# A change to a kernel

A Trainium2 kernel in raw Bass. Each change is traced through the code before it is run; then its result is given, and at the end why.

## The kernel

This version passes the check below. Parts that the changes do not touch are left out, as marked.

~~~python
from contextlib import ExitStack
import numpy as np
import concourse.bass as bass
from concourse import mybir
F32 = mybir.dt.float32
F32R = mybir.dt.float32r
I32 = mybir.dt.int32
ALU = mybir.AluOpType
ACT = mybir.ActivationFunctionType
AX = mybir.AxisListType
P = 128
BIG = -1.0e30
EPS = 1e-5
TABLE = 7
Z_X, Z_Y, CENTRE, MINUS_R, IS_PREFIX, IS_POSTFIX, IS_CLOZE = range(7)
def wait_past(eng, sem, count):
    if isinstance(count, int) and count <= 0:
        return
    eng.wait_ge(sem, count)
class Chain:
    def __init__(self, sem, per_batch):
        self.sem, self.per_batch, self.n, self.base = sem, per_batch, 0, 0
    def start(self, batch):
        self.n, self.base = 0, batch * self.per_batch
    def mark(self, ins):
        ins.then_inc(self.sem, 1)
        self.n += 1
        return self.n
    def wait(self, eng, n=None):
        eng.wait_ge(self.sem, self.base + (self.n if n is None else n))
    def end(self):
        assert self.n == self.per_batch, (self.n, self.per_batch)
def build(nc, x, condB_zX, condB_zY, condB_zR, itok_B_0_2, itok_B_0_7, itok_B_0_6,
          L1_W1, L1_b1, L1_v, L2_w, L2_b, L3_dw, L3_db, L3_uw, L3_ub, L3_g, L3_b, out):
    B, S, D = x.shape
    A = L1_W1.shape[1]
    NJ = S // P
    KD = D // P
    NC = NJ // 2
# ... lines 40 to 42 left out
    NB = NJ * NJ
    MASK = P + NB + NJ
    YB, XB, TB, OB = 3, 3, 2, 4
    with ExitStack() as ctx:
        def sb(name, shape, dt=F32):
            return ctx.enter_context(nc.sbuf_tensor(name, shape, dt))
        def ps(name, cols):
            return ctx.enter_context(nc.psum_tensor(name, [P, cols], F32))
        def sem(name):
            return ctx.enter_context(nc.semaphore(name))
# ... lines 53 to 56 left out
        ones = sb("ones", [P, P])
# ... lines 58 to 60 left out
        w1 = sb("w1", [P, KD, A])
        minus_half = sb("minus_half", [P, 1])
        raw3 = sb("raw3", [P, 3, B])
        iota_i = sb("iota_i", [P, NJ], I32)
        tok_i = sb("tok_i", [P, B], I32)
        tok_f = sb("tok_f", [P, B])
        table = sb("table", [P, TABLE, B])
        xn = sb("xn", [P, 2, 2, D + 2])
# ... lines 69 to 86 stand in the diff
        wd = sb("wd", [P, KD, P])
        vh = sb("vh", [P, KD, P], F32R)
        vl = sb("vl", [P, KD, P], F32R)
        wu = sb("wu", [P, D])
        wuh = sb("wuh", [P, D], F32R)
        wul = sb("wul", [P, D], F32R)
        b_col = sb("b_col", [P, KD])
# ... lines 94 to 108 stand in the diff
        ve = sb("ve", [P, TB])
# ... lines 110 to 118 stand in the diff
            return small[:, off[0] - n:off[0]]
        MI = cols(NJ)
        MDIAG, MCAR, M, NEGM = cols(NJ), cols(NJ), cols(NJ), cols(NJ)
        KM = cols(NB)
        ARG = cols(2 * NJ + NB)
        EX = cols(2 * NJ + NB)
        E_ROW, KAP, ALH = EX[:, 0:NJ], EX[:, NJ:NJ + NB], EX[:, NJ + NB:]
        ZD, CC, ZT, RZ, AL = cols(NJ), cols((KD + 1) * NJ), cols(NJ), cols(NJ), cols(NJ)
# ... lines 127 to 140 left out
        x1t_ready = sem("x1t_ready")
        h_ps = sem("h_ps")
        th_ready = sem("th_ready")
        sc_ps = sem("sc_ps")
        sn_ps = sem("sn_ps")
        sb_read = sem("sb_read")
# ... lines 147 to 150 left out
        g_ps = sem("g_ps")
        cc_ready = sem("cc_ready")
# ... lines 153 to 156 left out
        alb_ready = sem("alb_ready")
        pt_ready = sem("pt_ready")
        p_mm = sem("p_mm")
        x2s = sem("x2s")
        x2h_ready = sem("x2h_ready")
# ... lines 162 to 165 left out
        vl_ready = sem("vl_ready")
        bz_ps = sem("bz_ps")
        bz_ready = sem("bz_ready")
        wt_ps = sem("wt_ps")
        wth_ready = sem("wth_ready")
        wtl_ready = sem("wtl_ready")
        wuh_ready = sem("wuh_ready")
        wul_ready = sem("wul_ready")
        row_sum_ready = sem("row_sum_ready")
        bias_h = sem("bias_h")
        bias_ready = sem("bias_ready")
        g_ready = sem("g_ready")
        z_ps = sem("z_ps")
        zf_ready = sem("zf_ready")
        zl_ready = sem("zl_ready")
        y_ps = sem("y_ps")
# ... lines 182 to 187 left out
        dve_front = sem("dve_front")
# ... lines 189 to 192 left out
        stored = [sem(f"stored{i}") for i in range(OB)]
        CREDIT = NJ
        CONST_DMAS, CONST_MADE = 7, 4
        X_DMAS = [6] + [3] * (NC - 2) + [6]
        def x_count(n, c):
            return n * 16 * sum(X_DMAS[c % 2::2]) + 16 * sum(X_DMAS[c % 2:c + 1:2])
        def before(t, ring):
            return t - ring if t >= ring else max(u for u in range(NJ) if u % ring == t % ring) - NJ
        def half(h):
# ... lines 202 to 207 stand in the diff
            def col(a):
                return a.rearrange("(p o) -> p o", o=1)
            def spread(a):
                return a.rearrange("(o b) -> o b", o=1).to_broadcast([P, B])
            def load_constants():
                sp.dma_start(w1[:, :, :], L1_W1.rearrange("(k p) a -> p k a", p=P)).then_inc(const_in, 16)
                sp.dma_start(b1_col[:, :], col(L1_b1)).then_inc(const_in, 16)
                sp.dma_start(v_col[:, :], col(L1_v)).then_inc(const_in, 16)
                for q, z in enumerate((condB_zX, condB_zY, condB_zR)):
                    sp.dma_start(raw3[:, q, :], spread(z)).then_inc(const_in, 16)
                sp.dma_start(tok_i[:, :], spread(itok_B_0_2)).then_inc(const_in, 16)
            def load_x(n, c):
                sl, r0, size = c % 2, c * 2 * P, 2 * P
                wait_past(sp, l0_done, NC * n + c - 1)
                def get(dst, lo, hi):
# ... lines 223 to 227 left out
                    sp.dma_start(dst, src).then_inc(x_loaded[sl], 16)
# ... lines 229 to 244 left out
            def token(tok, n, count):
                return sp.value_load(tok.rearrange("(o b) -> o b", o=1)[:, bass.ds(n, 1)],
                                     min_val=0, max_val=count - 1)
            def load_weights(n):
                subject = token(itok_B_0_7, n, NSUB)
                profile = token(itok_B_0_6, n, NPROF)
                wait_past(sp, wt_ps, 2 * n)
                wait_past(sp, bz_ps, n)
                sp.dma_start(wn[:, :, :], L2_w[bass.ds(subject, 1), :, :].rearrange(
                    "s (k p) h -> p (s k) h", p=P)).then_inc(wt_loaded, 16)
                sp.dma_start(wd[:, :, :], L3_dw[bass.ds(profile, 1), :, :].rearrange(
                    "s (k p) h -> p (s k) h", p=P)).then_inc(wt_loaded, 16)
                sp.dma_start(b_col[:, :], L2_b[bass.ds(subject, 1), :].rearrange(
                    "s (k p) -> p (s k)", p=P), allow_slow_non_contiguous=True).then_inc(wt_loaded, 16)
# ... lines 259 to 265 stand in the diff
                wait_past(sp, wul_ready, n)
                wait_past(sp, g_ready, n)
                sp.dma_start(wu[:, :], L3_uw[bass.ds(profile, 1), :, :].rearrange("s p h -> p (s h)")
                             ).then_inc(up_loaded, 16)
                sp.dma_start(g_in[:, :], L3_g[bass.ds(profile, 1), :].to_broadcast([P, D])
                             ).then_inc(up_loaded, 16)
            def front(n):
# ... lines 273 to 278 left out
            front(0)
            with sp.Fori(1, B) as n:
                front(n)
        @block.gpsimd
        def _(pool):
# ... lines 284 to 288 left out
            def constants():
# ... lines 290 to 305 left out
                pool.memset(count[2], float(S - 1)).then_inc(const_made, 1)
                link(pool.memset(ones[:, :], 1.0))
# ... lines 308 to 312 left out
                pool.tensor_scalar(v_rep[:, :], ones[:, :], v_col[:, 0:1], 0.0, ALU.mult,
                                   ALU.add).then_inc(const_made, 2)
            def neighbours(n, c):
                sl = c % 2
                pool.wait_ge(x_loaded[sl], x_count(n, c))
                pool.tensor_tensor(xu[:, sl, :, :], xu[:, sl, :, :], xd[:, sl, :, :],
                                   ALU.add).then_inc(pool_b, 1)
                pool.wait_ge(halo, NC * n + c + 1)
                pool.wait_ge(pool_b, NC * n + c + 1)
                pool.tensor_tensor(xd[:, sl, :, :], xn[:, sl, :, 0:D], xn[:, sl, :, 2:D + 2],
# ... lines 323 to 339 stand in the diff
                r = t % TB
# ... lines 341 to 351 stand in the diff
                if b is not None:
                    root(b, NJ - 1)
# ... lines 354 to 363 stand in the diff
            def split_product(dst, parts, first, last):
                for q, (lhs, rhs) in enumerate(parts):
                    ins = mm(dst, lhs, rhs, start=first and q == 0, stop=last and q == len(parts) - 1,
                             skip_group_check=True)
# ... lines 368 to 374 stand in the diff
                    for j in range(2):
# ... lines 376 to 386 stand in the diff
                for h in range(2):
# ... lines 388 to 394 stand in the diff
            def down_through_w(n):
                pe.wait_ge(wn_ready, n + 1)
                pe.wait_ge(th_ready, 2 * n + 2)
                for hb in range(KD):
                    for ob in range(KD):
# ... lines 400 to 423 stand in the diff
                        ins = pe.transpose(pair[:, o:o + P], wn[:, ob, blk(hb)], ident[:, :])
# ... lines 425 to 469 stand in the diff
                pe.wait_ge(x3_ready, NJ * b + t + 1)
                if t == 0:
                    pe.wait_ge(wul_ready, b + 1)
                if t % (NJ // 2) == 0:
                    pe.wait_ge(zl_ready, 2 * b + t // (NJ // 2) + 1)
                mm(y[:, :], bias_rows_on[:, :], bias[:, 1, :], start=False, stop=False, skip_group_check=True)
# ... lines 476 to 515 stand in the diff
                return act.activation(dst, src, ACT.Identity)
            def centre(n, c):
                sl = c % 2
                act.wait_ge(x_loaded[sl], x_count(n, c))
                copy(xn[:, sl, :, 0:D + 2:D + 1], xn[:, sl, :, 2:D:D - 3]).then_inc(halo, 1)
                act.wait_ge(cur_ready, n + 1)
                wait_past(act, p_mm, KD * n)
# ... lines 523 to 536 stand in the diff
                                   bias=b1_col[:, 0:1]).then_inc(th_ready, 1)
            def exps(n):
                act.wait_ge(arg_ready, n + 1)
                wait_past(act, g_ps, n)
                act.activation(EX, ARG, ACT.Exp).then_inc(ex_ready, 1)
                act.wait_ge(negm_ready, n + 1)
                for j in range(NJ):
                    ins = act.activation(pn[:, blk(j)], pn[:, blk(j)], ACT.Exp, bias=NEGM[:, j:j + 1],
                                         accum_out=ZD[:, j:j + 1])
                ins.then_inc(p_exp, 1)
            def round_v(n):
                act.wait_ge(v_ps, n + 1)
                wait_past(act, z_ps, 2 * n)
                copy(vh[:, :, :], pair_a[:, 0:KD * P].rearrange("p (k q) -> p k q", k=KD)
                     ).then_inc(vh_ready, 1)
# ... lines 552 to 575 stand in the diff
                    act.wait_ge(z_ps, 2 * n + h + 1)
                    act.activation(zf[:, half(h)], pair_a[:, half(h)], ACT.Relu,
                                   bias=bz[:, 0:1]).then_inc(zf_ready, 1)
                    act.activation(zh[:, half(h)], pair_a[:, half(h)], ACT.Relu,
                                   bias=bz[:, 0:1]).then_inc(zf_ready, 1)
            def keep_x3(b, t):
                act.wait_ge(y_ps, NJ * b + t + 1)
                act.wait_ge(fin_done, NJ * b + before(t, XB) + 1 + CREDIT)
                copy(x3[:, t % XB, :], ys[t % YB][:, :]).then_inc(x3_ready, 1)
            def store(b, t):
# ... lines 586 to 632 stand in the diff
            def make_table():
                made = [0]
                def link(ins):
# ... lines 636 to 642 left out
                link(dve.tensor_scalar(table[:, MINUS_R, :], zr, -1.0, None, ALU.mult))
                link(dve.tensor_scalar(table[:, IS_PREFIX, :], tok_f[:, :], 0.0, None, ALU.is_equal))
                link(dve.tensor_scalar(table[:, IS_POSTFIX, :], tok_f[:, :], 1.0, None, ALU.is_equal))
                centre, cloze = table[:, CENTRE, :], table[:, IS_CLOZE, :]
                link(dve.tensor_scalar(centre, zx, -2.0, 1.0, ALU.mult, ALU.add))
                link(dve.scalar_tensor_tensor(out=centre, in0=zy, scalar=-2.0, in1=centre,
                                              op0=ALU.mult, op1=ALU.add))
# ... lines 650 to 654 left out
            def take_scalars(n):
                front.start(n)
                wait_past(dve, c_done, NC * n)
# ... lines 658 to 662 left out
                for kind, col in ((1, IS_POSTFIX), (0, IS_PREFIX)):
                    front.wait(dve)
# ... lines 665 to 667 left out
            def diffuse(n, c):
                sl = c % 2
                o = x1[:, 2 * c:2 * c + 2, :]
                dve.wait_ge(c_done, NC * n + c + 1)
                front.mark(dve.tensor_tensor(o, o, xn[:, sl, :, 1:D + 1], ALU.mult))
                dve.wait_ge(pool_a, NC * n + c + 1)
                dve.wait_ge(pool_b, NC * n + c + 1)
                front.wait(dve)
                front.mark(dve.scalar_tensor_tensor(out=o, in0=xd[:, sl, :, :], scalar=cur[:, Z_X:Z_X + 1],
                                                    in1=o, op0=ALU.mult, op1=ALU.add))
                front.wait(dve)
                dve.scalar_tensor_tensor(out=o, in0=xu[:, sl, :, :], scalar=cur[:, Z_Y:Z_Y + 1],
                                         in1=o, op0=ALU.mult, op1=ALU.add).then_inc(l0_done, 1)
            def add_identity(n):
                dve.wait_ge(wt_loaded, 64 * n + 64)
                diagonal = wn[:, :, :].rearrange("p k h -> p (k h)")
                for k in range(KD):
                    d = diagonal[:, k * (D + P):k * (D + P) + P]
                    ins = dve.tensor_tensor(d, d, ident[:, :], ALU.add)
                ins.then_inc(wn_ready, 1)
            def maxima(n):
# ... lines 689 to 699 left out
                ins.then_inc(sb_read, 1)
                front.wait(dve)
                front.mark(dve.tensor_reduce(MDIAG, pn[:, :].rearrange("p (j l) -> p j l", l=P),
                                             AX.X, ALU.max))
                dve.wait_ge(sb_read, n + 1)
                mi_all = MI.rearrange("p (o i) -> p o i", o=1).to_broadcast([P, NJ, NJ])
                front.mark(dve.tensor_tensor(by_j(KM), by_j(mask[:, P:P + NB]), mi_all, ALU.add))
                front.wait(dve)
                front.mark(dve.tensor_reduce(MCAR, by_j(KM), AX.X, ALU.max))
                front.wait(dve)
                front.mark(dve.tensor_tensor(M, MDIAG, MCAR, ALU.max))
                front.wait(dve)
                wait_past(dve, p_exp, n)
                dve.tensor_scalar(NEGM, M, -1.0, None, ALU.mult).then_inc(negm_ready, 1)
                dve.wait_ge(sn_ps, n + 1)
                front.mark(dve.tensor_tensor(ARG[:, 0:NJ], SN, MI, ALU.subtract))
                mcar_all = MCAR.rearrange("p (j o) -> p j o", o=1).to_broadcast([P, NJ, NJ])
                front.mark(dve.tensor_tensor(by_j(ARG[:, NJ:NJ + NB]), by_j(KM), mcar_all, ALU.subtract))
                dve.tensor_tensor(ARG[:, NJ + NB:], MCAR, M, ALU.subtract).then_inc(arg_ready, 1)
            def rest_v(n):
                dve.wait_ge(vh_ready, n + 1)
                dve.tensor_tensor(vl[:, :, :], pair_a[:, 0:KD * P].rearrange("p (k q) -> p k q", k=KD),
                                  vh[:, :, :].bitcast(F32), ALU.subtract).then_inc(vl_ready, 1)
# ... lines 723 to 736 stand in the diff
                front.wait(dve)
                front.mark(dve.tensor_tensor(ZT2, ZT, ZD, ALU.add))
                front.wait(dve)
                front.mark(dve.tensor_tensor(ZT, ZT2, mask[:, P + NB:MASK], ALU.mult))
                front.wait(dve)
                front.mark(dve.reciprocal(RZ, ZT))
                front.wait(dve)
                wait_past(dve, al_ps, n)
                dve.tensor_tensor(AL, ALH, RZ, ALU.mult).then_inc(al_ready, 1)
                for j in range(NJ):
                    ins = dve.scalar_tensor_tensor(out=pn[:, blk(j)], in0=pn[:, blk(j)],
                                                   scalar=RZ[:, j:j + 1], in1=ident[:, :],
                                                   op0=ALU.mult, op1=ALU.add)
                ins.then_inc(pn_ready, 1)
# ... lines 751 to 760 stand in the diff
                dve.wait_ge(wuh_ready, n + 1)
                dve.tensor_tensor(wul[:, :], wu[:, :], wuh[:, :].bitcast(F32),
# ... lines 763 to 783 stand in the diff
                    dve.wait_ge(zf_ready, 4 * n + 2 * h + 2)
                    dve.tensor_tensor(zl[:, half(h)], zf[:, half(h)], zh[:, half(h)].bitcast(F32),
                                      ALU.subtract).then_inc(zl_ready, 1)
            def normalise(b, t):
                y, r = ys[t % YB], t % TB
# ... lines 789 to 791 left out
                back.mark(dve.bn_stats(stats[:, r, :], y[:, :]))
                if t == 0:
                    back.wait(dve)
                    dve.memset(carrier[:, :], 0.0)
                else:
                    finish(b, t - 1)
                back.mark(dve.bn_aggr(mv[:, r, :], stats[:, r, :]))
# ... lines 799 to 856 stand in the diff
def kernel(**inputs):
    import concourse.bacc as bacc
# ... lines 859 to 861 left out
    for name in _INS:
        a = np.ascontiguousarray(inputs[name])
        arrays[f"in_{name}"] = a
        args.append(nc.dram_tensor(f"in_{name}", a.shape, mybir.dt.from_np(a.dtype),
# ... lines 866 to 869 left out
~~~

## The check

Each version is built for the chip and then run in the instruction-level simulator with its race detector on. The run must end, and the outputs must be finite and agree with the reference within bounds. A version can fail by a data race, a semaphore race, a deadlock, NaN or inf, wrong values, a read of memory that it has not written, or a refusal by the build. The simulator fills memory that was never written with NaN and refuses most reads of bytes that still belong to an earlier tile.

## Change 1, to the kernel above

~~~diff
--- before.py
+++ after.py
@@ -69,18 +69,21 @@
         xu = sb("xu", [P, 2, 2, D])
         xd = sb("xd", [P, 2, 2, D])
         x1 = sb("x1", [P, NJ, D])
-        x1t = sb("x1t", [P, KD, S])
         cur = sb("cur", [P, TABLE])
         mask = sb("mask", [P, MASK])
-        th = sb("th", [P, S])
         pn = sb("pn", [P, S])
-        pt = sb("pt", [P, S])
+        th_pt = sb("th_pt", [P, NJ, P + 1])
+        th, pt = th_pt[:, :, :].rearrange("p j l -> p (j l)")[:, 0:S], th_pt
         alb = sb("alb", [P, S])
-        small = sb("small", [P, 512])
-        prod = sb("prod", [P, KD + 1, NJ, NJ])
+        small = sb("small", [P, 3 * P])
+        prod = sb("prod", [P, 2, NJ, NJ])
         x2f = sb("x2f", [P, 2, S])
-        x2h = sb("x2h", [P, KD, S], F32R)
-        x2l = sb("x2l", [P, KD, S], F32R)
+        x1t, x2h, x2l = [], [], []
+        for q in range(2):
+            with nc.sbuf_tensor(f"x1t{q}", [P, KD, S], F32) as a:
+                x1t.append(a)
+            x2l.append(sb(f"x2l{q}", [P, KD, S], F32R))
+            x2h.append(sb(f"x2h{q}", [P, KD, S], F32R))
         wn = sb("wn", [P, KD, D])
         wth = sb("wth", [P, KD, D], F32R)
         wtl = sb("wtl", [P, KD, D], F32R)
@@ -94,15 +97,13 @@
         bd_col = sb("bd_col", [P, 1])
         bz = sb("bz", [P, 1])
         rows = sb("rows", [P, 3, D])
-        row_sum = sb("row_sum", [P, 2, D])
         bias = sb("bias", [P, 2, D], F32R)
         g_in = sb("g_in", [P, D])
         g_row = sb("g_row", [P, D])
-        zf = sb("zf", [P, S])
+        zf = x2f[:, 0, :]
         zh = sb("zh", [P, S], F32R)
         zl = sb("zl", [P, S], F32R)
         x3 = sb("x3", [P, XB, D])
-        t1 = sb("t1", [P, TB, D])
         o_sb = sb("o_sb", [P, OB, D])
         stats = sb("stats", [P, TB, 6])
         mv = sb("mv", [P, TB, 2])
@@ -110,9 +111,16 @@
         rstd = sb("rstd", [P, TB])
         carrier = sb("carrier", [P, 1])
         ys = [ps(f"y{i}", D) for i in range(YB)]
-        pair_a, pair_b = ps("pair_a", S), ps("pair_b", S)
-        cbank = ps("cbank", 512)
-        SN, ZG, BZ = cbank[:, 0:NJ], 8, 64
+        NF = 5
+        front_ps = ctx.enter_context(nc.psum_tensor("front_ps", [P, NF, 512], F32))
+        pair_a = front_ps[:, 0:2, :].rearrange("p b n -> p (b n)")
+        pair_b = front_ps[:, 2:4, :].rearrange("p b n -> p (b n)")
+        cbank = front_ps[:, 4, :]
+        SN, ZG = cbank[:, 0:NJ], cbank[:, NJ:2 * NJ]
+        BZ = pair_a[:, 512:513]
+        GROUPS = ((0, 3), (3, 6), (6, 8))
+        GROUP_BANK = ((0, 1, 2), (3, 4, 2))
+        NG = len(GROUPS)
         off = [0]
         def cols(n):
             off[0] += n
@@ -202,6 +210,14 @@
             return slice(h * HALF, (h + 1) * HALF)
         def blk(j):
             return slice(j * P, (j + 1) * P)
+        DIFFUSE_AT = ((0, 1), (2,), (3,), (), (), (), (), ())
+        def run(eng, program):
+            program(None, 0, 0)
+            with eng.Fori(0, B - 2, 2) as i:
+                program(i, i + 1, 1)
+                program(i + 1, i + 2, 0)
+            program(B - 2, B - 1, 1)
+            program(B - 1, None, 0)
         block = ctx.enter_context(nc.Block())
         @block.sync
         def _(sp):
@@ -259,7 +275,7 @@
                 wait_past(sp, bz_ready, n)
                 sp.dma_start(bd_col[:, :], L3_db[bass.ds(profile, 1), :].rearrange("s p -> p s")
                              ).then_inc(wt_loaded, 16)
-                wait_past(sp, row_sum_ready, 2 * n)
+                wait_past(sp, bias_ready, n)
                 for q, (a, i) in enumerate(((L2_b, subject), (L3_b, profile), (L3_ub, profile))):
                     sp.dma_start(rows[:, q, :], a[bass.ds(i, 1), :].to_broadcast([P, D])
                                  ).then_inc(row_loaded, 16)
@@ -323,17 +339,16 @@
                                    ALU.add).then_inc(pool_a, 1)
             def sum_rows(n):
                 pool.wait_ge(row_loaded, 48 * n + 48)
-                wait_past(pool, bias_ready, n)
-                pool.tensor_tensor(row_sum[:, 0, :], rows[:, 0, :], rows[:, 1, :],
+                pool.tensor_tensor(rows[:, 0, :], rows[:, 0, :], rows[:, 1, :],
                                    ALU.add).then_inc(row_sum_ready, 1)
-                pool.tensor_tensor(row_sum[:, 1, :], rows[:, 2, :], rows[:, 1, :],
+                pool.tensor_tensor(rows[:, 2, :], rows[:, 2, :], rows[:, 1, :],
                                    ALU.subtract).then_inc(row_sum_ready, 1)
             def bias_rest(n):
                 wait_past(pool, rstd_ready, NJ * n)
                 pool.wait_ge(row_sum_ready, 2 * n + 2)
                 pool.wait_ge(bias_h, n + 1)
                 rest = bias[64:P, :, :]
-                pool.tensor_tensor(rest, row_sum[64:P, :, :], rest.bitcast(F32),
+                pool.tensor_tensor(rest, rows[64:P, 0:3:2, :], rest.bitcast(F32),
                                    ALU.subtract).then_inc(bias_ready, 1)
                 pool.wait_ge(bias_ready, n + 1)
             def root(b, t):
@@ -341,11 +356,12 @@
                 pool.wait_ge(ve_ready, NJ * b + t + 1)
                 pool.tensor_tensor(rstd[:, r:r + 1], ve[:, r:r + 1], minus_half[:, :],
                                    ALU.pow).then_inc(rstd_ready, 1)
-            def program(b, n):
+            def program(b, n, q):
                 for t in range(NJ):
-                    if n is not None and t < NC:
-                        neighbours(n, t)
-                    if n is not None and t == 5:
+                    if n is not None:
+                        for c in DIFFUSE_AT[t]:
+                            neighbours(n, c)
+                    if n is not None and t == 3:
                         sum_rows(n)
                     if b is not None and t >= 1:
                         root(b, t - 1)
@@ -354,10 +370,7 @@
                 if n is not None:
                     bias_rest(n)
             constants()
-            program(None, 0)
-            with pool.Fori(0, B - 1) as i:
-                program(i, i + 1)
-            program(B - 1, None)
+            run(pool, program)
         @block.tensor
         def _(pe):
             mm = pe.matmul
@@ -368,7 +381,7 @@
                 return ins
             def transpose_x1(n, c):
                 pe.wait_ge(l0_done, NC * n + c + 1)
-                wait_past(pe, *((zf_ready, 4 * n), (x2s, KD * n), (x1t_ready, NC * n + 1),
+                wait_past(pe, *((wtl_ready, 2 * n), (wtl_ready, 2 * n), (x1t_ready, NC * n + 1),
                                 (x1t_ready, NC * n + 2))[c])
                 pair = (pair_a, pair_b)[c % 2]
                 for k in range(KD):
@@ -376,11 +389,11 @@
                         ins = pe.transpose(pair[:, k * 2 * P + j * P:k * 2 * P + (j + 1) * P],
                                            x1[:, 2 * c + j, blk(k)], ident[:, :])
                 ins.then_inc(xt_ps, 1)
-            def score_hidden(n):
+            def score_hidden(n, q):
                 pe.wait_ge(x1t_ready, NC * n + NC)
                 for h in range(2):
                     for k in range(KD):
-                        ins = mm(pair_a[:, half(h)], w1[:, k, :], x1t[:, k, half(h)],
+                        ins = mm(pair_a[:, half(h)], w1[:, k, :], x1t[q][:, k, half(h)],
                                  start=k == 0, stop=k == KD - 1)
                     ins.then_inc(h_ps, 1)
             def scores(n):
@@ -388,7 +401,7 @@
                     pe.wait_ge(th_ready, 2 * n + h + 1)
                     mm(pair_b[:, half(h)], v_rep[:, :], th[:, half(h)], start=True, stop=True
                        ).then_inc(sc_ps, 1)
-                wait_past(pe, bz_ready, n)
+                wait_past(pe, x2s, KD * NG * n)
                 for j in range(NJ):
                     ins = mm(SN[:, j:j + 1], th[:, blk(j)], v_col[:, :], start=True, stop=True)
                 ins.then_inc(sn_ps, 1)
@@ -400,24 +413,15 @@
                         ins = mm(pair_a[:, blk(hb)], wn[:, ob, blk(hb)], wd[:, ob, :],
                                  start=ob == 0, stop=ob == KD - 1)
                 ins.then_inc(v_ps, 1)
+                for ob in range(KD):
+                    ins = mm(BZ, wd[:, ob, :], b_col[:, ob:ob + 1], start=ob == 0, stop=ob == KD - 1)
+                ins.then_inc(bz_ps, 1)
             def block_sums(n):
                 pe.wait_ge(ex_ready, n + 1)
-                mm(cbank[:, ZG:ZG + NJ], ones[:, :], E_ROW, start=True, stop=True)
-                for k in range(KD):
-                    for j in range(NJ):
-                        o = ZG + (k + 1) * NJ + j
-                        ins = mm(cbank[:, o:o + 1], x1[:, j, blk(k)], E_ROW[:, j:j + 1],
-                                 start=True, stop=True)
-                ins.then_inc(g_ps, 1)
-            def adapter_bias(n):
-                pe.wait_ge(cc_ready, n + 1)
-                for ob in range(KD):
-                    ins = mm(cbank[:, BZ:BZ + 1], wd[:, ob, :], b_col[:, ob:ob + 1],
-                             start=ob == 0, stop=ob == KD - 1)
-                ins.then_inc(bz_ps, 1)
+                mm(ZG, ones[:, :], E_ROW, start=True, stop=True).then_inc(g_ps, 1)
             def transpose_w(n, q):
-                pe.wait_ge(*((vl_ready, n + 1), (sb_read, n + 1))[q])
-                pair = (pair_a, pair_b)[q]
+                pe.wait_ge(*((x2s, KD * NG * (n + 1)), (zf_ready, 4 * n + 4))[q])
+                pair = (pair_b, pair_a)[q]
                 for hb in (2 * q, 2 * q + 1):
                     for ob in range(KD):
                         o = (hb % 2) * D + ob * P
@@ -425,45 +429,53 @@
                 ins.then_inc(wt_ps, 1)
             def transpose_p(n):
                 pe.wait_ge(pn_ready, n + 1)
-                pe.wait_ge(wtl_ready, 2 * n + 1)
+                pe.wait_ge(vl_ready, n + 1)
+                pe.wait_ge(bz_ready, n + 1)
                 for j in range(NJ):
                     ins = pe.transpose(pair_a[:, blk(j)], pn[:, blk(j)], ident[:, :])
                 ins.then_inc(pt_ps, 1)
             def transpose_alpha(n):
                 pe.wait_ge(al_ready, n + 1)
-                pe.wait_ge(wtl_ready, 2 * n + 2)
+                pe.wait_ge(sb_read, n + 1)
                 for j in range(NJ):
                     ins = pe.transpose(pair_b[:, blk(j)], AL[:, j:j + 1].to_broadcast([P, P]), ident[:, :])
                 ins.then_inc(al_ps, 1)
             def pool_own_block(n, k):
-                pe.wait_ge(*((pt_ready, n + 1), (alb_ready, n + 1), (x2s, KD * n + 1),
-                             (x2s, KD * n + 2))[k])
-                pair = (pair_a, pair_b)[k % 2]
-                for j in range(NJ):
-                    ins = mm(pair[:, blk(j)], x1[:, j, blk(k)], pt[:, blk(j)], start=True, stop=True)
+                for g, (j0, j1) in enumerate(GROUPS):
+                    last = [u for u in range(NG * k + g)
+                            if GROUP_BANK[u // NG % 2][u % NG] == GROUP_BANK[k % 2][g]]
+                    if last:
+                        pe.wait_ge(x2s, KD * NG * n + last[-1] + 1)
+                    else:
+                        pe.wait_ge(*((pt_ready, n + 1) if k == 0 and g < 2 else (alb_ready, n + 1)))
+                    for j in range(j0, j1):
+                        o = (j - j0) * (P + 1)
+                        ins = mm(front_ps[:, GROUP_BANK[k % 2][g], o:o + P + 1], x1[:, j, blk(k)],
+                                 pt[:, j, :], start=True, stop=True)
                 ins.then_inc(p_mm, 1)
-            def adapter_down(n):
-                pe.wait_ge(x2s, KD * n + 3)
+            def adapter_down(n, q):
+                pe.wait_ge(x2s, KD * NG * n + 2 * NG + 2)
                 pe.wait_ge(vl_ready, n + 1)
                 for h in range(2):
                     for k in range(KD):
                         if h == 0:
                             pe.wait_ge(x2l_ready, KD * n + k + 1)
                         ins = split_product(pair_a[:, half(h)], (
-                            (vh[:, k, :], x2h[:, k, half(h)]), (vl[:, k, :], x2h[:, k, half(h)]),
-                            (vh[:, k, :], x2l[:, k, half(h)])), k == 0, k == KD - 1)
+                            (vh[:, k, :], x2h[q][:, k, half(h)]), (vl[:, k, :], x2h[q][:, k, half(h)]),
+                            (vh[:, k, :], x2l[q][:, k, half(h)])), k == 0, k == KD - 1)
                     ins.then_inc(z_ps, 1)
-            def linear(b, t):
+            def linear(b, q, t):
                 y = ys[t % YB]
                 if t == 0:
                     pe.wait_ge(bias_ready, b + 1)
-                    pe.wait_ge(wtl_ready, 2 * b + 2)
                 pe.wait_ge(y_free, NJ * b + before(t, YB) + 1 + CREDIT)
                 mm(y[:, :], bias_rows_on[:, :], bias[:, 0, :], start=True, stop=False, skip_group_check=True)
                 for k in range(KD):
+                    if t == 0 and k % 2 == 0:
+                        pe.wait_ge(wtl_ready, 2 * b + k // 2 + 1)
                     ins = split_product(y[:, :], (
-                        (x2h[:, k, blk(t)], wth[:, k, :]), (x2h[:, k, blk(t)], wtl[:, k, :]),
-                        (x2l[:, k, blk(t)], wth[:, k, :])), False, k == KD - 1)
+                        (x2h[q][:, k, blk(t)], wth[:, k, :]), (x2h[q][:, k, blk(t)], wtl[:, k, :]),
+                        (x2l[q][:, k, blk(t)], wth[:, k, :])), False, k == KD - 1)
                 ins.then_inc(y_ps, 1)
             def adapter_up(b, t):
                 y = ys[t % YB]
@@ -476,40 +488,44 @@
                 ins = split_product(y[:, :], ((zh[:, blk(t)], wuh[:, :]), (zh[:, blk(t)], wul[:, :]),
                                               (zl[:, blk(t)], wuh[:, :])), False, True)
                 ins.then_inc(u_ps, 1)
-            def program(b, n):
+            def program(b, n, q):
                 for t in range(NJ):
                     if b is not None:
-                        linear(b, t)
+                        linear(b, 1 - q, t)
                     if n is not None:
-                        if 2 <= t <= 5:
-                            transpose_x1(n, t - 2)
-                        if t == 5:
-                            score_hidden(n)
-                        if t == 6:
+                        if t == 1:
+                            transpose_x1(n, 0)
+                            transpose_x1(n, 1)
+                        if t == 2:
+                            transpose_x1(n, 2)
+                        if t == 3:
+                            transpose_x1(n, 3)
+                            score_hidden(n, q)
+                        if t == 4:
                             scores(n)
                             down_through_w(n)
+                        if t == 5:
+                            block_sums(n)
+                        if t == 6:
+                            transpose_p(n)
+                            transpose_alpha(n)
+                            pool_own_block(n, 0)
+                            pool_own_block(n, 1)
                         if t == 7:
-                            block_sums(n)
+                            pool_own_block(n, 2)
+                            pool_own_block(n, 3)
                     if b is not None and t >= 1:
                         adapter_up(b, t - 1)
                 if n is not None:
                     transpose_w(n, 0)
-                    transpose_w(n, 1)
-                    adapter_bias(n)
                 if b is not None:
                     adapter_up(b, NJ - 1)
                 if n is not None:
-                    transpose_p(n)
-                    transpose_alpha(n)
-                    for k in range(KD):
-                        pool_own_block(n, k)
-                    adapter_down(n)
+                    adapter_down(n, q)
+                    transpose_w(n, 1)
             pe.wait_ge(const_made, CONST_MADE)
             pe.wait_ge(table_made, 1)
-            program(None, 0)
-            with pe.Fori(0, B - 1) as i:
-                program(i, i + 1)
-            program(B - 1, None)
+            run(pe, program)
         @block.scalar
         def _(act):
             def copy(dst, src):
@@ -523,14 +539,14 @@
                 act.activation(x1[:, 2 * c:2 * c + 2, :], xn[:, sl, :, 1:D + 1], ACT.Identity,
                                bias=cur[:, CENTRE:CENTRE + 1], scale=cur[:, MINUS_R:MINUS_R + 1]
                                ).then_inc(c_done, 1)
-            def keep_x1t(n, c):
+            def keep_x1t(n, q, c):
                 act.wait_ge(xt_ps, NC * n + c + 1)
-                wait_past(act, h_ps, 2 * n)
+                wait_past(act, y_ps, NJ * (n - 1))
                 pair = (pair_a, pair_b)[c % 2]
-                copy(x1t[:, :, c * 2 * P:(c + 1) * 2 * P],
+                copy(x1t[q][:, :, c * 2 * P:(c + 1) * 2 * P],
                      pair[:, :].rearrange("p (k q) -> p k q", k=KD)).then_inc(x1t_ready, 1)
             def hidden(n):
-                wait_past(act, sn_ps, n)
+                wait_past(act, p_mm, KD * n)
                 for h in range(2):
                     act.wait_ge(h_ps, 2 * n + h + 1)
                     act.activation(th[:, half(h)], pair_a[:, half(h)], ACT.Tanh,
@@ -552,24 +568,24 @@
             def round_w(n, q):
                 act.wait_ge(wt_ps, 2 * n + q + 1)
                 wait_past(act, y_ps, NJ * n)
-                copy(wth[:, 2 * q:2 * q + 2, :], (pair_a, pair_b)[q][:, :].rearrange(
+                copy(wth[:, 2 * q:2 * q + 2, :], (pair_b, pair_a)[q].rearrange(
                     "p (k q) -> p k q", k=2)).then_inc(wth_ready, 1)
             def round_up(n):
                 act.wait_ge(up_loaded, 32 * n + 32)
                 wait_past(act, u_ps, NJ * n)
                 copy(wuh[:, :], wu[:, :]).then_inc(wuh_ready, 1)
                 act.wait_ge(row_sum_ready, 2 * n + 2)
-                copy(bias[:, :, :], row_sum[:, :, :]).then_inc(bias_h, 1)
+                copy(bias[:, :, :], rows[:, 0:3:2, :]).then_inc(bias_h, 1)
             def keep_p(n):
                 act.wait_ge(pt_ps, n + 1)
-                wait_past(act, p_mm, KD * n)
-                copy(pt[:, :], pair_a[:, :]).then_inc(pt_ready, 1)
+                copy(pt[:, :, P], E_ROW)
+                copy(pt[:, :, 0:P], pair_a.rearrange("p (j l) -> p j l", l=P)).then_inc(pt_ready, 1)
                 act.wait_ge(al_ps, n + 1)
-                wait_past(act, x2s, KD * n)
+                wait_past(act, x2s, KD * NG * n)
                 copy(alb[:, :], pair_b[:, :]).then_inc(alb_ready, 1)
-            def round_x2(n, k):
-                act.wait_ge(x2s, KD * n + k + 1)
-                copy(x2h[:, k, :], x2f[:, k % 2, :]).then_inc(x2h_ready, 1)
+            def round_x2(n, q, k):
+                act.wait_ge(x2s, NG * (KD * n + k + 1))
+                copy(x2h[q][:, k, :], x2f[:, k % 2, :]).then_inc(x2h_ready, 1)
             def adapter_relu(n):
                 act.wait_ge(bz_ready, n + 1)
                 for h in range(2):
@@ -586,47 +602,52 @@
                 act.wait_ge(fin_done, NJ * b + t + 1 + CREDIT)
                 act.dma_start(out[bass.ds(b, 1), blk(t), :].rearrange("b p d -> p (b d)"),
                               o_sb[:, t % OB, :]).then_inc(stored[t % OB], 16)
-            def program(b, n):
+            def program(b, n, q):
                 for t in range(NJ):
-                    if n is not None and t < NC:
-                        centre(n, t)
+                    if n is not None:
+                        for c in DIFFUSE_AT[t]:
+                            centre(n, c)
                     if b is not None:
                         keep_x3(b, t)
                         if t >= 3:
                             store(b, t - 3)
                     if n is not None:
-                        if 2 <= t <= 5:
-                            keep_x1t(n, t - 2)
-                        if t == 5:
+                        if t == 1:
+                            keep_x1t(n, q, 0)
+                            keep_x1t(n, q, 1)
+                        if t == 2:
+                            keep_x1t(n, q, 2)
+                        if t == 3:
+                            keep_x1t(n, q, 3)
                             hidden(n)
-                        if t == 6:
+                        if t == 4:
                             round_v(n)
                             exps(n)
-                if n is not None:
-                    round_w(n, 0)
-                    round_w(n, 1)
+                        if t == 6:
+                            keep_p(n)
+                            round_x2(n, q, 0)
+                            round_x2(n, q, 1)
+                        if t == 7:
+                            round_x2(n, q, 2)
+                            round_x2(n, q, 3)
                 if b is not None:
                     store(b, NJ - 3)
                 if n is not None:
-                    keep_p(n)
+                    round_w(n, 0)
                     round_up(n)
                 if b is not None:
                     store(b, NJ - 2)
                     store(b, NJ - 1)
                 if n is not None:
-                    for k in range(KD):
-                        round_x2(n, k)
                     adapter_relu(n)
+                    round_w(n, 1)
             act.wait_ge(const_in, 16 * CONST_DMAS)
-            program(None, 0)
-            with act.Fori(0, B - 1) as i:
-                program(i, i + 1)
-            program(B - 1, None)
+            run(act, program)
             for q in range(OB):
                 act.wait_ge(stored[q], 16 * (B * NJ // OB) + 16)
         @block.vector
         def _(dve):
-            front = Chain(dve_front, 16 + NC * 2)
+            front = Chain(dve_front, 24 + NC * 2)
             back = Chain(dve_back, 2 * NJ)
             def by_j(a):
                 return a.rearrange("p (a b) -> p a b", b=NJ)
@@ -723,14 +744,10 @@
             def probabilities(n):
                 dve.wait_ge(g_ps, n + 1)
                 dve.wait_ge(ex_ready, n + 1)
-                kap = by_j(KAP).rearrange("p (o a) b -> p o (a b)", o=1).to_broadcast([P, KD + 1, NB])
-                sums = cbank[:, ZG:ZG + (KD + 1) * NJ].rearrange("p (k o i) -> p k o i", k=KD + 1, o=1
-                                                                ).to_broadcast([P, KD + 1, NJ, NJ])
-                front.mark(dve.tensor_tensor(prod[:, :, :, :], sums,
-                                             kap.rearrange("p k (a b) -> p k a b", b=NJ), ALU.mult))
-                front.wait(dve)
-                dve.tensor_reduce(CC, prod[:, :, :, :].rearrange("p k a b -> p (k a) b"),
-                                  AX.X, ALU.add).then_inc(cc_ready, 1)
+                front.mark(dve.tensor_tensor(prod[:, 0, :, :], ZG.rearrange("p (o i) -> p o i", o=1
+                                             ).to_broadcast([P, NJ, NJ]), by_j(KAP), ALU.mult))
+                front.wait(dve)
+                dve.tensor_reduce(CC[:, 0:NJ], prod[:, 0, :, :], AX.X, ALU.add).then_inc(cc_ready, 1)
                 dve.wait_ge(cc_ready, n + 1)
                 front.mark(dve.tensor_tensor(ZT, ALH, CC[:, 0:NJ], ALU.mult))
                 dve.wait_ge(p_exp, n + 1)
@@ -751,10 +768,10 @@
             def adapter_bias(n):
                 dve.wait_ge(bz_ps, n + 1)
                 wait_past(dve, zf_ready, 4 * n)
-                dve.tensor_tensor(bz[:, :], cbank[:, BZ:BZ + 1], bd_col[:, :], ALU.add).then_inc(bz_ready, 1)
+                dve.tensor_tensor(bz[:, :], BZ, bd_col[:, :], ALU.add).then_inc(bz_ready, 1)
             def rest_w(n, q):
                 dve.wait_ge(wth_ready, 2 * n + q + 1)
-                dve.tensor_tensor(wtl[:, 2 * q:2 * q + 2, :], (pair_a, pair_b)[q][:, :].rearrange(
+                dve.tensor_tensor(wtl[:, 2 * q:2 * q + 2, :], (pair_b, pair_a)[q].rearrange(
                     "p (k q) -> p k q", k=2), wth[:, 2 * q:2 * q + 2, :].bitcast(F32),
                     ALU.subtract).then_inc(wtl_ready, 1)
             def rest_up(n):
@@ -763,21 +780,35 @@
                                   ALU.subtract).then_inc(wul_ready, 1)
                 dve.wait_ge(up_loaded, 32 * n + 32)
                 dve.tensor_copy(g_row[:, :], g_in[:, :]).then_inc(g_ready, 1)
+            def carry_terms(n, k):
+                dve.wait_ge(p_mm, KD * n + k + 1)
+                for g, (j0, j1) in enumerate(GROUPS):
+                    sums = front_ps[:, GROUP_BANK[k % 2][g], 0:(j1 - j0) * (P + 1)].rearrange(
+                        "p (o i c) -> p o i c", o=1, c=P + 1)[:, :, :, P]
+                    ins = dve.tensor_tensor(prod[:, k % 2, :, j0:j1], sums.to_broadcast([P, NJ, j1 - j0]),
+                                            by_j(KAP)[:, :, j0:j1], ALU.mult)
+                front.mark(ins)
             def add_carry(n, k):
-                dve.wait_ge(p_mm, KD * n + k + 1)
-                dve.wait_ge(alb_ready, n + 1)
+                front.wait(dve)
+                carry = CC[:, (k + 1) * NJ:(k + 2) * NJ]
+                front.mark(dve.tensor_reduce(carry, prod[:, k % 2, :, :], AX.X, ALU.add))
                 wait_past(dve, x2h_ready, KD * n + k - 1)
                 wait_past(dve, x2l_ready, KD * n + k - 1)
-                pair = (pair_a, pair_b)[k % 2]
-                for j in range(NJ):
-                    o = (k + 1) * NJ + j
-                    ins = dve.scalar_tensor_tensor(out=x2f[:, k % 2, blk(j)], in0=alb[:, blk(j)],
-                                                   scalar=CC[:, o:o + 1], in1=pair[:, blk(j)],
-                                                   op0=ALU.mult, op1=ALU.add)
-                ins.then_inc(x2s, 1)
-            def rest_x2(n, k):
+                if k == 0:
+                    dve.wait_ge(alb_ready, n + 1)
+                    wait_past(dve, zl_ready, 2 * n)
+                front.wait(dve)
+                for g, (j0, j1) in enumerate(GROUPS):
+                    for j in range(j0, j1):
+                        o = (j - j0) * (P + 1)
+                        ins = dve.scalar_tensor_tensor(
+                            out=x2f[:, k % 2, blk(j)], in0=alb[:, blk(j)], scalar=carry[:, j:j + 1],
+                            in1=front_ps[:, GROUP_BANK[k % 2][g], o:o + P], op0=ALU.mult, op1=ALU.add)
+                    ins.then_inc(x2s, 1)
+            def rest_x2(n, q, k):
                 dve.wait_ge(x2h_ready, KD * n + k + 1)
-                dve.tensor_tensor(x2l[:, k, :], x2f[:, k % 2, :], x2h[:, k, :].bitcast(F32),
+                dve.wait_ge(x2s, NG * (KD * n + k + 1))
+                dve.tensor_tensor(x2l[q][:, k, :], x2f[:, k % 2, :], x2h[q][:, k, :].bitcast(F32),
                                   ALU.subtract).then_inc(x2l_ready, 1)
             def rest_z(n):
                 for h in range(2):
@@ -799,58 +830,65 @@
                 back.wait(dve)
                 dve.tensor_scalar(ve[:, r:r + 1], mv[:, r, 1:2], EPS, None, ALU.add).then_inc(ve_ready, 1)
                 dve.wait_ge(g_ready, b + 1)
-                dve.scalar_tensor_tensor(out=t1[:, r, :], in0=y[:, :], scalar=mv[:, r, 0:1], in1=g_row[:, :],
+                dve.wait_ge(stored[t % OB], 16 * (NJ // OB * b + t // OB) + 16)
+                dve.scalar_tensor_tensor(out=o_sb[:, t % OB, :], in0=y[:, :], scalar=mv[:, r, 0:1], in1=g_row[:, :],
                                          op0=ALU.subtract, op1=ALU.mult).then_inc(y_free, 1)
             def finish(b, t):
                 r = t % TB
                 dve.wait_ge(rstd_ready, NJ * b + t + 1)
                 dve.wait_ge(y_free, NJ * b + t + 1 + CREDIT)
                 dve.wait_ge(x3_ready, NJ * b + t + 1)
-                dve.wait_ge(stored[t % OB], 16 * (2 * b + t // OB) + 16)
                 back.wait(dve)
-                dve.scalar_tensor_tensor(out=o_sb[:, t % OB, :], in0=t1[:, r, :], scalar=rstd[:, r:r + 1],
+                dve.scalar_tensor_tensor(out=o_sb[:, t % OB, :], in0=o_sb[:, t % OB, :], scalar=rstd[:, r:r + 1],
                                          in1=x3[:, t % XB, :], op0=ALU.mult, op1=ALU.add
                                          ).then_inc(fin_done, 1)
-            def program(b, n):
+            def program(b, n, q):
                 for t in range(NJ):
                     if n is not None:
                         if t == 0:
                             take_scalars(n)
-                        if t < NC:
-                            diffuse(n, t)
-                        if t == 5:
+                        for c in DIFFUSE_AT[t]:
+                            diffuse(n, c)
+                        if t == 3:
                             add_identity(n)
-                        if t == 6:
+                        if t == 4:
                             maxima(n)
                             rest_v(n)
+                            adapter_bias(n)
+                        if t == 5:
+                            probabilities(n)
+                        if t == 6:
+                            carry_terms(n, 0)
+                            add_carry(n, 0)
+                            carry_terms(n, 1)
+                            rest_x2(n, q, 0)
+                            add_carry(n, 1)
+                        if t == 7:
+                            carry_terms(n, 2)
+                            rest_x2(n, q, 1)
+                            add_carry(n, 2)
+                            carry_terms(n, 3)
+                            rest_x2(n, q, 2)
+                            add_carry(n, 3)
+                            rest_x2(n, q, 3)
                     if b is not None and t >= 1:
                         normalise(b, t - 1)
                 if n is not None:
-                    probabilities(n)
                     rest_w(n, 0)
-                    rest_w(n, 1)
-                    adapter_bias(n)
                 if b is not None:
                     normalise(b, NJ - 1)
                     finish(b, NJ - 1)
                 if n is not None:
                     rest_up(n)
-                    add_carry(n, 0)
-                    for k in range(1, KD):
-                        add_carry(n, k)
-                        rest_x2(n, k - 1)
-                    rest_x2(n, KD - 1)
                     rest_z(n)
+                    rest_w(n, 1)
                     front.end()
             dve.sem_inc(y_free, CREDIT)
             dve.sem_inc(fin_done, CREDIT)
-            for q in range(OB):
-                dve.sem_inc(stored[q], 16)
+            for slot in range(OB):
+                dve.sem_inc(stored[slot], 16)
             make_table()
-            program(None, 0)
-            with dve.Fori(0, B - 1) as i:
-                program(i, i + 1)
-            program(B - 1, None)
+            run(dve, program)
 _INS = ["x", "condB_zX", "condB_zY", "condB_zR", "itok_B_0_2", "itok_B_0_7", "itok_B_0_6",
         "L1_cond_W1", "L1_cond_b1", "L1_cond_v", "L2_cond_weight", "L2_cond_bias", "L3_cond_down_w",
         "L3_cond_down_b", "L3_cond_up_w", "L3_cond_up_b", "L3_cond_ln_g", "L3_cond_ln_b"]
~~~

### Trace

1. Hunks in order.
- Buffers: `th`/`pt` share `th_pt`; `small` is 384 columns; `prod` is 2 planes; `x1t[q]` is released so that `x2l[q]` follows it; `x2h`/`x2l` are doubled; `row_sum` and `t1` go; `zf` is `x2f[:, 0, :]`.
- PSUM: `front_ps` has 5 banks, `pair_a` 0-1, `pair_b` 2-3, `cbank` 4; `BZ` is bank 1, column 0.
- `run` unrolls by two with parity q; `DIFFUSE_AT` moves chunks.
- SP/Pool: `rows` summed in place, load behind `bias_ready`.
- PE: new waits, 129-column pooling in bank groups, moved stages.
- ACT: keep, round and store placement.
- DVE: `carry_terms`, per-group `x2s`, Chain 24, `o_sb` in place of `t1`.

2. Space, with NJ=8, KD=4, D=512, S=1024. Removed: x1t 16K, th/pt 8K, x2h/x2l 32K, row_sum 4K, zf 4K, t1 4K, plus parts of prod and small. Added: th_pt 4128 B and 64K for the x2 pairs. The footprint shrinks by about 1 KiB. `small`: 8+32+64+80+80+8+40+24 is 336, plus a ZT2 of 8 that the hidden line must give: 344, under 384. PSUM is 3+5 = 8 banks.

3. Does aliasing x1t with x2l break? x1t0 and x2l0 are both 16 KiB, so after release x2l0 takes exactly x1t0's bytes. `keep_x1t(n)` waits `y_ps, NJ*(n-1)`, the last linear of batch n-2, the earlier user of that parity; PE completes matmuls in order, so adapter_down(n-2) is also over. `rest_x2(n)` writes x2l long after `h_ps`, through th_ready, scores, probabilities and p_mm. Each name is fully written before it is read. At i=0 the wait is for 0, already true.

4. Parity: program(None,0,0); loop pairs (i,i+1,1) and (i+1,i+2,0); then (B-2,B-1,1) and (B-1,None,0). With even B, batch n always uses n%2, and `linear(b, 1 - q, t)` reads b%2. B is not printed; the unroll presumes it even.

5. th versus pt. `hidden` waits `p_mm, KD*n`, so pooling of the previous batch has read pt. keep_p writes after `pt_ps`, which follows pn_ready, arg and sn_ps, so th is consumed. Column P is copied first and pt_ready sits on the second ACT copy; the Trainium skill calls the ACT queue strict FIFO. E_ROW is written by ACT, but DVE waits ex_ready before pn_ready and thence pt_ps, so the read is ordered. All 129 columns are written.

6. Pool groups. For u=3k+g, banks are k even (0,1,2), k odd (3,4,2).
- k=0: g 0,1 wait pt_ready; g=2 waits alb_ready, after ACT read pair_b.
- k=1: banks 3 and 4 wait alb_ready. SN and ZG were read before al_ready. Bank 2 waits x2s +3, which is u=2.
- k=2: waits +1, +2, +6. k=3: waits +4, +5, +9.
`add_carry` increments per group in that order, after carry_terms has read the same group. Widths are 3*129=387, within 512; each matmul is a lone start/stop, so clearing bank bits loses nothing.
adapter_down waits 12n+8, which is u=7, the last use of bank 1. transpose_w(0) waits 12(n+1).

7. Bank 1 with BZ. down_through_w waits th_ready 2n+2, so both halves of pair_a are read. V occupies bank 0 while ACT rounds bank 0; BZ writes bank 1. `transpose_p` waits vl_ready and bz_ready. b_col and wd arrived: wn_ready follows wt_loaded 64n+64, which covers all four loads. SP reloads wd behind bz_ps and wt_ps. No collision.

8. Next batch: transpose_x1 c=0,1 wait wtl_ready 2n, so both rest_w reads of pair_b and pair_a are finished. scores waits x2s 12n before SN overwrites bank 4. transpose_w(1) waits zf_ready 4n+4, after ACT's four reads of pair_a; round_w and rest_w use the same swapped pairs.

9. DVE numerics. The product is sums[i]*KAP[j,i], reduced over i, as before; x1·E_ROW now comes from column 128 of the pooled matmul. One PSUM input per instruction, as the skill demands. prod plane 0 is rewritten for k=2 only after front.wait in add_carry(1) covers the reduce of k=0; the probabilities reduce is covered by cc_ready. Marks added are 4+4=8, and the constant goes 16 to 24. KAP is now read through t=7; exps(n+1) waits arg_ready, a later DVE instruction on a FIFO queue.

10. x2f/zf. adapter_relu writes zf after z_ps, which needs x2l_ready 4n+4, so x2f[0] has been read by both engines. add_carry(n+1, 0) waits `zl_ready, 2*n`, in its own n. zh is ordered by ACT's earlier u_ps wait in round_up.

11. rows. SP waits `bias_ready, n`: bias_rest has read rows, and it waited bias_h, so ACT has read them too. Slots 0 and 2 hold row0+row1 and row2-row1, and `0:3:2` picks them.

12. o_sb. normalise(b,4) waits stored[0] ≥ 16(2b+1)+16: the initial 16 plus 2b+1 stores, including store(b,0), on ACT at t=3. normalise(b,7) needs store(b,3), ACT t=6, which needs finish(b,3), DVE t=5. finish reads o_sb after y_free for that tile, so the same-engine read is fenced.

13. Does the new order close a cycle?
- t=1: PE transposes need l0_done from DVE t=0 and wtl from the previous program; normalise(b,0) needs adapter_up(b,0), later in PE t=1.
- t=4: PE scores need ACT t=3 hidden; DVE maxima, ACT round_v, DVE rest_v follow, and adapter_bias needs PE t=4.
- t=6: pool_own_block(1) waits for add_carry(0), which needs alb_ready from ACT t=6, whose store(b,3) needs DVE t=5. ACT round_x2(1) needs add_carry(1), which needs no later PE work.
- t=7: linear(b,7) needs normalise(b,4), DVE t=5; pool_own_block(3) needs add_carry(2); ACT keep_x3(b,7) needs finish(b,4), DVE t=6.
- Tail: adapter_up(b,7) precedes adapter_down; round_up's u_ps is therefore met; transpose_w(1) follows adapter_relu, then ACT round_w(1), DVE rest_w(1).
Every wait points to an earlier place. SP's waits in `load_weights` concern the previous batch; the `front` order is left out, but no printed wait points ahead.

14. No fault was found. The riskiest new access is the shared bank 2 across all four pooled k, closed by `pe.wait_ge(x2s, KD * NG * n + last[-1] + 1)`; next is x1t over x2l, closed by `wait_past(act, y_ps, NJ * (n - 1))`. Residual doubt lies in the builder's treatment of a released tensor and in an even B. The forecast is a pass.

Verdict before the run: it passes the check (chance of passing: 82 in 100).

### Result

The version passed the check.

## Why change 1 passed

A near version was refused by the build:

~~~text
AssertionError: ran out of SBUF while allocating tensor o_sb (dt.float32[128, 4, 512]); need 8192B, have 5152B (base=224192, top=229344)
  line 907, in kernel: build(nc, *args, out)
  line 108, in build: o_sb = sb("o_sb", [P, OB, D])
  line 48, in sb: return ctx.enter_context(nc.sbuf_tensor(name, shape, dt))
~~~

From that version to this one:

~~~diff
--- before.py
+++ after.py
@@ -76,5 +76,5 @@
         th, pt = th_pt[:, :, :].rearrange("p j l -> p (j l)")[:, 0:S], th_pt
         alb = sb("alb", [P, S])
-        small = sb("small", [P, 512])
+        small = sb("small", [P, 3 * P])
         prod = sb("prod", [P, 2, NJ, NJ])
         x2f = sb("x2f", [P, 2, S])
@@ -105,5 +105,4 @@
         zl = sb("zl", [P, S], F32R)
         x3 = sb("x3", [P, XB, D])
-        t1 = sb("t1", [P, TB, D])
         o_sb = sb("o_sb", [P, OB, D])
         stats = sb("stats", [P, TB, 6])
@@ -649,5 +648,5 @@
         @block.vector
         def _(dve):
-            front = Chain(dve_front, 16 + NC * 2)
+            front = Chain(dve_front, 24 + NC * 2)
             back = Chain(dve_back, 2 * NJ)
             def by_j(a):
@@ -832,5 +831,6 @@
                 dve.tensor_scalar(ve[:, r:r + 1], mv[:, r, 1:2], EPS, None, ALU.add).then_inc(ve_ready, 1)
                 dve.wait_ge(g_ready, b + 1)
-                dve.scalar_tensor_tensor(out=t1[:, r, :], in0=y[:, :], scalar=mv[:, r, 0:1], in1=g_row[:, :],
+                dve.wait_ge(stored[t % OB], 16 * (NJ // OB * b + t // OB) + 16)
+                dve.scalar_tensor_tensor(out=o_sb[:, t % OB, :], in0=y[:, :], scalar=mv[:, r, 0:1], in1=g_row[:, :],
                                          op0=ALU.subtract, op1=ALU.mult).then_inc(y_free, 1)
             def finish(b, t):
@@ -839,7 +839,6 @@
                 dve.wait_ge(y_free, NJ * b + t + 1 + CREDIT)
                 dve.wait_ge(x3_ready, NJ * b + t + 1)
-                dve.wait_ge(stored[t % OB], 16 * (2 * b + t // OB) + 16)
                 back.wait(dve)
-                dve.scalar_tensor_tensor(out=o_sb[:, t % OB, :], in0=t1[:, r, :], scalar=rstd[:, r:r + 1],
+                dve.scalar_tensor_tensor(out=o_sb[:, t % OB, :], in0=o_sb[:, t % OB, :], scalar=rstd[:, r:r + 1],
                                          in1=x3[:, t % XB, :], op0=ALU.mult, op1=ALU.add
                                          ).then_inc(fin_done, 1)
~~~

The place where it could most easily have broken is SBUF space, since `x2h` and `x2l` are doubled. The rule comes from the message: an allocation must fit between `base` and `top`. In the near version `o_sb` needed 8192 B at base=224192 with top=229344, so 5152 B were left and 3040 B were missing.

Two of the differing lines free bytes ahead of `o_sb`. Dropping `t1` frees 2·512·4 = 4096 B, which alone covers the gap. `small = sb("small", [P, 3 * P])` frees another 512 B. The base becomes 219584, `o_sb` ends at 227776, and 1568 B remain for the small tensors that follow.

Without `t1`, the half-finished tile lives in `o_sb[:, t % OB, :]`. The `stored[t % OB]` wait therefore moves from `finish` into `normalise`, ahead of the first write, so the slot's earlier store has been read out. `finish` then reads the tile only after `y_free`.

The near version also kept `16 + NC * 2` in the chain, while `carry_terms` and `add_carry` add eight marks. `front.end()` would likely have stopped that build next (not run).

The Trainium skill's SBUF page gives about 208 KiB usable. The message's top is 229344 B, 32 B under 224 KiB; it is an end address and not the usable size, so the two do not conflict.

On a chip. No chip run of this version is shown, and a pass in the simulator leaves that open.

The trace in hindsight. The forecast was right. Step 2 decided space: removed 70912 B, added 4128 + 65536 = 69664 B, a net 1248 B less than a kernel that fitted, which matches its "about 1 KiB". Its 344 columns of `small` also recount. Step 12 closed the reuse of `o_sb`, and step 9 the chain count of 24. The bank waits in step 6 recount: +3 for k=1, then +1, +2, +6, then +4, +5, +9. Steps 2 (the `ZT2` columns) and 13 (the order in `front`) rested on left-out lines, and step 4 (even B) on the shape of `x`, which is not printed. The pass settles the doubts about the released tensor and even B for this build and simulator.

To carry over. When a change doubles buffers and pays by dropping another, sum the SBUF bytes up to each allocation; where a dropped temporary's data moves into an output slot, check that the wait for that slot's last store stands before the new first write.
